# A change to a kernel

A Trainium2 kernel in raw Bass. Each change is traced through the code before it is run; then its result is given, and at the end why.

## The inputs

From the reference program:

~~~python
kernel_name = 'mk_sandwich_d2_jaxref_r8_b8f403'
~~~

The reference program's inputs, by name, type and shape:

~~~text
L0_attn_x: float32 [4, 1024, 128]
L0_attn_W_in: float32 [512, 128]
L0_attn_conv_w: float32 [256, 1, 3]
L0_attn_conv_b: float32 [256]
L0_attn_W_xproj: float32 [40, 256]
L0_attn_W_dt: float32 [256, 8]
L0_attn_b_dt: float32 [256]
L0_attn_A_log: float32 [256, 16]
L0_attn_D: float32 [256]
L0_attn_W_out: float32 [128, 256]
L0_ffn_gate_w: float32 [8, 128]
L0_ffn_W1: float32 [8, 128, 512]
L0_ffn_b1: float32 [8, 512]
L0_ffn_W2: float32 [8, 512, 128]
L0_ffn_b2: float32 [8, 128]
L0_ffn_sW1: float32 [128, 512]
L0_ffn_sb1: float32 [512]
L0_ffn_sW2: float32 [512, 128]
L0_ffn_sb2: float32 [128]
L1_attn_Wq: float32 [128, 512]
L1_attn_Wkv: float32 [128, 1024]
L1_attn_Wout: float32 [512, 128]
L1_attn_lambda_q1: float32 [32]
L1_attn_lambda_k1: float32 [32]
L1_attn_lambda_q2: float32 [32]
L1_attn_lambda_k2: float32 [32]
L1_attn_gamma: float32 [64]
L1_ffn_ln1_w: float32 [128]
L1_ffn_ln1_b: float32 [128]
L1_ffn_ln2_w: float32 [128]
L1_ffn_ln2_b: float32 [128]
L1_ffn_smha_sim: float32 [128, 8]
L1_ffn_smha_gates: float32 [8]
L1_ffn_q_proj: float32 [8, 128, 128]
L1_ffn_k_proj: float32 [8, 128, 128]
L1_ffn_v_proj: float32 [8, 128, 128]
L1_ffn_o_proj: float32 [8, 128, 128]
L1_ffn_moe_sim: float32 [128, 8]
L1_ffn_moe_gates: float32 [8]
L1_ffn_w1: float32 [8, 128, 128]
L1_ffn_w2: float32 [8, 128, 128]
~~~

## The kernel

This version passes the check below. Parts that the changes do not touch are left out, as marked.

~~~python
import math
from contextlib import ExitStack
import numpy as np
import concourse.bass as bass
from concourse import mybir
F32 = mybir.dt.float32
F16 = mybir.dt.float16
BF16 = mybir.dt.bfloat16
U32 = mybir.dt.uint32
ALU = mybir.AluOpType
ACT = mybir.ActivationFunctionType
AX = mybir.AxisListType.X
NB, T, C = 4, 1024, 128
NT = T // 128
LAMBDA_INIT = 0.8 - 0.6 * math.exp(-0.3)
PARAMS = {
    "x": (NB * T, C), "winT": (128, 512), "convw": (128, 2, 3), "convb": (128, 2),
    "wx": (128, 2, 104), "wdt": (8, 256), "bdt": (128, 2), "alog": (128, 2, 16), "dcol": (128, 2),
    "woT": (128, 2, 128),
    "gwT": (128, 8), "w1": (128, 9, 512), "b1": (128, 9, 4), "w2": (128, 9, 4, 128), "b2": (9, 128),
    "wqk": (128, 1024), "wv": (128, 512), "wout": (128, 4, 128), "lam": (4, 32), "gam": (128, 1),
    "lnp": (4, 128), "sims": (128, 2, 8), "gates": (2, 8),
# ... lines 23 to 25 left out
class Step:
    def __init__(self, queue, emit, after, sem=None):
        self.queue, self.emit, self.after, self.sem = queue, emit, after, sem
        self.awaited, self.count = False, 0
class Slot:
    def __init__(self, ap):
        self.ap, self.free = ap, []
class Ring:
    def __init__(self, aps):
        self.slots, self.n = [Slot(a) for a in aps], 0
    def take(self):
        s = self.slots[self.n % len(self.slots)]
        self.n += 1
        return s
def flat(xs):
    out = []
    for x in xs:
        if isinstance(x, (list, tuple)):
            out += flat(x)
        elif x is not None:
            out.append(x)
    return out
def program(nc, d, out, phases="MFAD"):
    ctx = ExitStack()
    with ctx:
        def sb(name, shape, dt=F32):
            return ctx.enter_context(nc.sbuf_tensor(name, shape, dt))[tuple(slice(None) for _ in shape)]
        def sem(name):
            return ctx.enter_context(nc.semaphore(name))
        ps = [ctx.enter_context(nc.psum_tensor(f"ps{i}", [128, 1024], F32)) for i in range(4)]
        bank = [Slot(ps[i // 2][:, 512 * (i % 2):512 * (i % 2) + 512]) for i in range(8)]
        queues = {q: [] for q in ("pe", "act", "dve", "pool", "sp")}
        own = {q: sem("s_" + q) for q in queues}
        def add(q, emit, *after, sem=None):
            s = Step(q, emit, flat(after), sem)
            for a in s.after:
                a.awaited = True
            queues[q].append(s)
            return s
        def mm(o, l, r, st, sp, *after):
            return add("pe", lambda e: e.matmul(o, l, r, start=st, stop=sp), *after)
        def tr(o, i, idn, *after):
            return add("pe", lambda e: e.transpose(o, i, idn), *after)
        def act(o, i, f, *after, bias=0.0, scale=1.0, acc=None):
            if f == ACT.Copy:
                return add("act", lambda e: e.activation(o, i, f, scale=scale), *after)
            return add("act", lambda e: e.activation(o, i, f, bias=bias, scale=scale, accum_out=acc), *after)
        def tt(o, a, b, op, *after, q="dve"):
            return add(q, lambda e: e.tensor_tensor(o, a, b, op), *after)
        def ts(o, a, s1, s2, op0, op1, *after, q="dve"):
            if op1 is None:
                return add(q, lambda e: e.tensor_scalar(o, a, s1, None, op0), *after)
            return add(q, lambda e: e.tensor_scalar(o, a, s1, s2, op0, op1), *after)
        def stt(o, a, s, b, op0, op1, *after):
            return add("dve", lambda e: e.scalar_tensor_tensor(out=o, in0=a, scalar=s, in1=b, op0=op0, op1=op1),
                       *after)
        def cp(o, a, *after, q="dve"):
            return add(q, lambda e: e.tensor_copy(o, a), *after)
        def red(o, a, op, *after, negate=False):
            return add("dve", lambda e: e.tensor_reduce(o, a, AX, op, negate=negate), *after)
        def recip(o, a, *after):
            return add("dve", lambda e: e.reciprocal(o, a), *after)
        def dma(o, i, s, *after, q="sp"):
            return add(q, lambda e: e.dma_start(o, i), *after, sem=s)
        def fill(o, v, *after, q="dve"):
            return add(q, lambda e: e.memset(o, v), *after)
        X = sb("X", [128, 32, 128])
        ident = sb("ident", [128, 128])
        iota8 = sb("iota8", [128, 8])
        tri = sb("tri", [128, 128])
        SEL = sb("sel", [128, 4096], BF16)
        sel = SEL[0:96, :].rearrange("p (n c) -> p n c", n=32)
        half = sb("half", [128, 3, 64])
        lnp = sb("lnp", [128, 4, 128])
        small = {}
        for k in ("convw", "convb", "wx", "bdt", "alog", "dcol", "gwT", "b1", "gam", "sims", "woT"):
            small[k] = sb(k, list(PARAMS[k]))
        wdt = sb("wdt", [104, 256])
        b2 = sb("b2", [9, 128])
# ... lines 105 to 107 left out
        BIG = sb("BIG", [128, 9216])
        WB = sb("WB", [128, 9216])
        s_x = [sem(f"s_x{b}") for b in range(NB)]
        s_c = sem("s_c")
        consts = []
        def load(dst, name, view=None):
            consts.append(dma(dst, d[name] if view is None else view, s_c))
        xin = d["x"].rearrange("(n p) c -> p n c", p=128)
        xload = [dma(X[:, 0:8, :], xin[:, 0:8, :], s_x[0])]
        load(ident[:, :], "ident")
        load(winT[:, :], "winT")
        for k in ("convw", "convb", "wx", "bdt", "alog", "dcol", "gwT", "b1", "gam", "sims", "woT"):
            ap = small[k]
            load(ap[tuple(slice(None) for _ in PARAMS[k])], k)
        load(wdt[96:104, :], "wdt")
        load(iota8[:, :], "iota8")
# ... lines 124 to 130 left out
        K = consts[-1]
        for b in range(1, NB):
            xload.append(dma(X[:, 8 * b:8 * b + 8, :], xin[:, 8 * b:8 * b + 8, :], s_x[b]))
        H0 = fill(half[:, 0, :], -0.5, q="pool")
        H1 = fill(half[:, 1, :], 0.5, q="pool")
        xtok = {b: [xload[b]] for b in range(NB)}
        st_ring = Ring([sb(f"st{i}", [128, 8, 10]) for i in range(4)])
        def layernorm(src, deps, dst, dst_free):
            n = len(src)
            s = st_ring.take()
            st, fr = s.ap, s.free
            a = [add("dve", (lambda j: lambda e: e.bn_stats(st[:, j, 0:6], src[j]))(j), deps[j], fr)
                 for j in range(n)]
            g = [add("dve", (lambda j: lambda e: e.bn_aggr(st[:, j, 6:8], st[:, j, 0:6]))(j), a[j])
                 for j in range(n)]
            e1 = ts(st[:, 0:n, 8:9], st[:, 0:n, 7:8], 1e-5, None, ALU.add, None, g[-1], q="pool")
            e2 = tt(st[:, 0:n, 9:10], st[:, 0:n, 8:9], half[:, 0, 0:n].rearrange("p (n o) -> p n o", o=1),
                    ALU.pow, e1, H0, q="pool")
            yield 3
            o = [ts(dst[j], src[j], st[:, j, 6:7], st[:, j, 9:10], ALU.subtract, ALU.mult, e2, dst_free)
                 for j in range(n)]
            s.free = [o[-1]]
            return o
        big = Ring([BIG[:, 1024 * i:1024 * i + 1024] for i in range(9)])
        ln_buf = Ring([sb(f"lnb{i}", [128, 8, 128]) for i in range(2)])
        xT_ring = Ring([sb(f"xT{i}", [128, 1024]) for i in range(2)])
        def transposes(src, deps, dstslot, banks, ev="act"):
            fr = dstslot.free
            toks = []
            n = len(src)
            for h in range((n + 3) // 4):
                bk = banks[h % len(banks)]
                m = min(4, n - 4 * h)
                t = [tr(bk.ap[:, 128 * j:128 * j + 128], src[4 * h + j], ident[:, :], deps[4 * h + j], K,
                        bk.free) for j in range(m)]
                o, i = dstslot.ap[:, 512 * h:512 * h + 128 * m], bk.ap[:, 0:128 * m]
                if ev == "act":
                    c = act(o, i, ACT.Copy, t[-1], fr)
                else:
                    c = cp(o, i, t[-1], fr)
                bk.free = [c]
                toks.append(c)
            return toks, t[-1]
        def tiles_of(b):
            return [X[:, 8 * b + j, :] for j in range(8)]
        def residual(src, deps, b, src_slots, q="dve"):
            s = ln_buf.take()
            o = yield from layernorm(src, deps, [s.ap[:, j, :] for j in range(8)], s.free)
            for sl in src_slots:
                sl.free = [o[-1]]
            r = tt(X[:, 8 * b:8 * b + 8, :], X[:, 8 * b:8 * b + 8, :], s.ap[:, :, :], ALU.add, o[-1], xtok[b], q=q)
            s.free = [r]
            xtok[b] = [r]
            return r
        MA = sb("MA", [128, 5 * 2048 + 2052])
        zs, uc, dl, du, yy = [MA[:, 2048 * i:2048 * i + 2048].rearrange("p (c t) -> p c t", c=2) for i in range(5)]
        up = MA[:, 10240:12292].rearrange("p (c t) -> p c t", c=2)
        aneg = sb("aneg", [128, 32])
        BC = sb("bc", [128, 3072], BF16)
        bc = BC[0:96, :].rearrange("p (k t) -> p k t", k=3)
        mfree = {k: [] for k in ("up", "zs", "uc", "dl", "du", "yy", "bc")}
        pad = [fill(up[:, c, k:k + 1], 0.0, q="pool") for c in range(2) for k in (0, 1025)][-1]
        a1 = act(aneg[:, :], small["alog"][:, :, :].rearrange("p c n -> p (c n)"), ACT.Exp, K)
        A_OK = ts(aneg[:, :], aneg[:, :], -1.0, None, ALU.mult, None, a1)
        S_OK = []
        for k in range(3):
            o, i = sel[32 * k:32 * k + 32, :, :], ident[32 * k:32 * k + 32, 32 * k:32 * k + 32].rearrange(
                "p (n o) -> p n o", o=1).to_broadcast([32, 32, 128])
            S_OK.append(cp(o, i, K) if k == 2 else act(o, i, ACT.Copy, K))
        done = set()
        def mamba(b):
            B = bank[0:4]
            s = ln_buf.take()
            o = yield from layernorm(tiles_of(b), [xtok[b]] * 8, [s.ap[:, j, :] for j in range(8)], s.free)
            yield 5
            xs = xT_ring.take()
            xt, last = transposes([s.ap[:, j, :] for j in range(8)], o, xs, B[0:2])
            s.free = [last]
            yield 2
            zt, ut = [], []
            k = 0
            for c in (2, 3, 0, 1):
                for h in range(2):
                    bk = B[k % 4]
                    k += 1
                    m = mm(bk.ap, winT[:, 128 * c:128 * c + 128], xs.ap[:, 512 * h:512 * h + 512], True, True,
                           xt[h], bk.free, K)
                    if c < 2:
                        t = act(up[:, c, 1 + 512 * h:513 + 512 * h], bk.ap, ACT.Copy, m, mfree["up"])
                        ut.append(t)
                    else:
                        t = act(zs[:, c - 2, 512 * h:512 * h + 512], bk.ap, ACT.Silu, m, mfree["zs"])
                        zt.append(t)
                    bk.free = [t]
                    yield 0.9
                xs.free = [m]
            cw, cb = small["convw"], small["convb"]
            cv = [big.take() for _ in range(2)]
            u = []
            for c in range(2):
                t = ts(cv[c].ap, up[:, c, 0:1024], cw[:, c, 0:1], cb[:, c:c + 1], ALU.mult, ALU.add,
                       ut[2 * c + 1], pad, cv[c].free)
                yield 1.2
                t = stt(cv[c].ap, up[:, c, 1:1025], cw[:, c, 1:2], cv[c].ap, ALU.mult, ALU.add, t)
                yield 1.2
                t = stt(cv[c].ap, up[:, c, 2:1026], cw[:, c, 2:3], cv[c].ap, ALU.mult, ALU.add, t)
                yield 1.2
                u.append(act(uc[:, c, :], cv[c].ap, ACT.Silu, t, mfree["uc"]))
                cv[c].free = [u[c]]
            mfree["up"] = [t]
            yield 1
            p0 = ps[0]
            for h in range(2):
                for c in range(2):
                    m = mm(p0[0:104, 512 * h:512 * h + 512], small["wx"][:, c, :], uc[:, c, 512 * h:512 * h + 512],
                           c == 0, c == 1, u[c], B[0].free, B[1].free)
                    yield 0.9
            r1 = big.take()
            rr = r1.ap[0:96, :]
            hi = cp(bc[:, 1, :], p0[0:96, :], m, mfree["bc"])
            dtb = big.take()
            dt = act(dtb.ap[96:104, :], p0[96:104, :], ACT.Copy, m, dtb.free)
            x1 = tt(rr, p0[0:96, :], bc[:, 1, :], ALU.subtract, hi, r1.free)
            B[0].free = B[1].free = [x1, dt]
            yield 2.2
            mid = cp(bc[:, 2, :], rr, x1)
            lo = tt(bc[:, 0, :], rr, bc[:, 2, :], ALU.subtract, mid)
            r1.free = [lo]
            yield 2
            f1 = cp(bc[32:64, 0, :], bc[32:64, 2, :], lo)
            bcok = [cp(bc[0:32, 0, :], bc[0:32, 1, :], f1)]
            dts = []
            vs, es = [], []
            for c in range(2):
# ... lines 265 to 271 left out
                t1 = act(v.ap, pp[:, :], ACT.Identity, m, v.free, bias=bd)
                t2 = act(e.ap, pp[:, :], ACT.Abs, m, e.free, bias=bd)
                bb[0].free = bb[1].free = [t2]
                vs.append((v, t1))
                es.append((e, t2))
                yield 2
            dtb.free = [m]
            yield 2
            es = [(e, act(e.ap, e.ap, ACT.Exp, t, scale=-1.0)) for e, t in es]
            us = [big.take() for _ in range(2)]
            ls = [big.take() for _ in range(2)]
            u1 = [ts(us[c].ap, es[c][0].ap, 1.0, None, ALU.add, None, es[c][1], us[c].free) for c in range(2)]
            ll = [act(ls[c].ap, us[c].ap, ACT.Ln, u1[c], ls[c].free) for c in range(2)]
            t = [stt(us[c].ap, us[c].ap, -1.0, es[c][0].ap, ALU.add, ALU.subtract, u1[c], ll[c])
                 for c in range(2)]
            yield 4
            for c in range(2):
                es[c][0].free = [t[c]]
            t = [tt(us[c].ap, ls[c].ap, us[c].ap, ALU.subtract, t[c]) for c in range(2)]
            for c in range(2):
                ls[c].free = [t[c]]
            dd = [stt(dl[:, c, :], vs[c][0].ap, 0.0, us[c].ap, ALU.max, ALU.add, t[c], vs[c][1], mfree["dl"])
                  for c in range(2)]
            yield 4
# ... lines 296 to 299 left out
            def row(n, k):
                for h in range(2):
                    m = mm(ps[k][:, 512 * h:512 * h + 512], sel[:, 16 * k + n, :], bc[:, 0, 512 * h:512 * h + 512],
                           True, True, bcok, S_OK, B[2 * k].free, B[2 * k + 1].free)
                return m
            def decay(n):
                da = [big.take() for _ in range(2)]
                return da, [act(da[c].ap, dl[:, c, :], ACT.Exp, dd[c], da[c].free, A_OK,
                                scale=aneg[:, 16 * c + n:16 * c + n + 1]) for c in range(2)]
            mb, mc, (da, ta) = row(0, 0), row(0, 1), decay(0)
            yield 2.4
            for n in range(16):
# ... lines 312 to 314 left out
                def scan(c):
                    o, a0 = db[c].ap, da[c].ap
                    return add("dve", lambda e: e.tensor_tensor_scan(o, a0, o, 0.0, ALU.mult, ALU.add),
                               ta[c], tb[c])
# ... lines 319 to 325 left out
                if n == 0:
                    th = [tt(yy[:, c, :], db[c].ap, ps[1][:, :], ALU.mult, mc, sc[c], mfree["yy"])
                          for c in range(2)]
                    yt = th
                    for c in range(2):
                        db[c].free = [th[c]]
                else:
                    th = [tt(db[c].ap, db[c].ap, ps[1][:, :], ALU.mult, mc, sc[c]) for c in range(2)]
                    yt = [tt(yy[:, c, :], yy[:, c, :], db[c].ap, ALU.add, th[c], yt[c], q="pool")
                          for c in range(2)]
                    for c in range(2):
                        db[c].free = [yt[c]]
                B[2].free = B[3].free = [th[1]]
                yield 2.2
                if n < 15:
                    mc = row(n + 1, 1)
            mfree["bc"], mfree["dl"], mfree["du"] = [mc], [ta[1]], [tb[1]]
            t = [stt(yy[:, c, :], uc[:, c, :], small["dcol"][:, c:c + 1], yy[:, c, :], ALU.mult, ALU.add, yt[c])
                 for c in range(2)]
            mfree["uc"] = [t[1]]
            yield 4
            t = [tt(yy[:, c, :], yy[:, c, :], zs[:, c, :], ALU.mult, t[c], zt) for c in range(2)]
            yield 2
            mfree["zs"] = [t[1]]
            deps = []
            for j in range(8):
                for c in range(2):
                    m = mm(ps[0][:, 128 * j:128 * j + 128], yy[:, c, 128 * j:128 * j + 128],
                           small["woT"][:, c, :], c == 0, c == 1, t[c], B[0].free, B[1].free)
                deps.append(m)
                if j % 2:
                    yield 0.9
            mfree["yy"] = [m]
            yield 2
            yield from residual([ps[0][:, 128 * j:128 * j + 128] for j in range(8)], [deps[3]] * 4 + [deps[7]] * 4, b, B[0:2])
            done.add(b)
            yield 8
        w1 = WB[:, 0:4608].rearrange("p (e f) -> p e f", e=9)
        w2 = WB[:, 4608:9216].rearrange("p (e f h) -> p e f h", e=9, f=4)
        HR = sb("HR", [128, 4096])
        OS = sb("OS", [128, 256])
        hr = Ring([HR[:, 512 * i:512 * i + 512] for i in range(8)])
        acc_r = Ring([sb(f"acc{i}", [128, 8, 128]) for i in range(1)])
        gbuf = Ring([sb(f"g{i}", [128, 8, 64]) for i in range(1)])
        gidx = Ring([sb(f"gi{i}", [128, 8, 8], U32) for i in range(2)])
        combT = sb("combT", [9, 1024])
        cfree = []
        def top2(lg, deps, out0, out1, mx, g8, free):
            gi = gidx.take()
            lt = []
            a = [add("dve", (lambda j: lambda e: e.max(mx[:, j, :], lg[:, j, :]))(j), deps, free)
                 for j in range(8)]
            lt = [add("dve", (lambda j: lambda e: e.max_index(gi.ap[:, j, :], mx[:, j, :], lg[:, j, :]))(j),
                      a[j], gi.free) for j in range(8)]
            f = cp(g8, gi.ap[:, :, :], lt)
            gi.free = [f]
            io = iota8[:, :].rearrange("p (o e) -> p o e", o=1).to_broadcast([128, 8, 8])
            r0 = tt(out0, io, g8[:, :, 0:1].to_broadcast([128, 8, 8]), ALU.is_equal, f, K)
            r1 = tt(out1, io, g8[:, :, 1:2].to_broadcast([128, 8, 8]), ALU.is_equal, f)
            return r0, r1, a
        UC = 1.1
        DC = 1.1
        def moe(b):
            MB, YB = bank[4:6], bank[6:8]
            while b not in done:
                yield 1
            s = ln_buf.take()
            o = yield from layernorm(tiles_of(b), [xtok[b]] * 8, [s.ap[:, j, :] for j in range(8)], s.free)
            yield 6
            xs = xT_ring.take()
            xt, last = transposes([s.ap[:, j, :] for j in range(8)], o, xs, MB)
            s.free = [last]
            yield 2
            bk = YB[0]
            for j in range(8):
                m = mm(bk.ap[:, 8 * j:8 * j + 8], xs.ap[:, 128 * j:128 * j + 128], small["gwT"][:, :], True, True,
                       xt, bk.free)
            gs = gbuf.take()
            g = gs.ap
            G = lambda i: g[:, :, 8 * i:8 * i + 8]
            lg = cp(G(0), bk.ap[:, 0:64].rearrange("p (j e) -> p j e", e=8), m, gs.free)
            bk.free = [lg]
            yield 2
            t0, t1, a = top2(G(0), lg, G(2), G(3), G(1), G(4), gs.free)
            r = tt(G(5)[:, :, 0:1], G(1)[:, :, 1:2], G(1)[:, :, 0:1], ALU.subtract, a)
            r = act(G(5)[:, :, 1:2], G(5)[:, :, 0:1], ACT.Exp, r)
            yield 3
            r1 = ts(G(5)[:, :, 2:3], G(5)[:, :, 1:2], 1.0, None, ALU.add, None, r)
            r2 = recip(G(5)[:, :, 3:4], G(5)[:, :, 2:3], r1)
            r3 = tt(G(5)[:, :, 4:5], G(5)[:, :, 3:4], G(5)[:, :, 1:2], ALU.mult, r2)
            c1 = tt(G(2), G(2), G(5)[:, :, 3:4].to_broadcast([128, 8, 8]), ALU.mult, r2, t0)
            c2 = tt(G(3), G(3), G(5)[:, :, 4:5].to_broadcast([128, 8, 8]), ALU.mult, r3, t1)
            c3 = tt(G(6), G(2), G(3), ALU.add, c1, c2)
            c4 = fill(G(7), 1.0, gs.free)
            comb = g[:, :, 48:57]
            for h in range(2):
                bk = YB[h]
                for j in range(4):
                    m = tr(bk.ap[0:9, 128 * j:128 * j + 128], comb[:, 4 * h + j, :], ident[:, :], c3, c4, bk.free)
                ct = act(combT[:, 512 * h:512 * h + 512], bk.ap[0:9, :], ACT.Copy, m, cfree)
                bk.free = [ct]
            yield 2
            ac = acc_r.take()
            accs = [None] * 8
            plan = [(h, e) for h in range(2) for e in (8, 0, 1, 2, 3, 4, 5, 6, 7)]
            def down(k):
                h, e = plan[k]
                hs, bk = hid.pop(k), YB[k % 2]
                for j in range(4):
                    o = bk.ap[:, 128 * j:128 * j + 128]
                    if e == 8:
                        mm(o, combT[:, 512 * h + 128 * j:512 * h + 128 * j + 128], b2[:, :], True, False, ct,
                           bk.free)
                    for f in range(4):
                        m = mm(o, hs[f][0].ap[:, 128 * j:128 * j + 128], w2[:, e, f, :], f == 0 and e != 8, f == 3,
                               hs[f][1], bk.free)
                    if j < 3:
                        yield DC
                for f in range(4):
                    hs[f][0].free = [m]
                got[k] = m
            def combine(k):
                h, e = plan[k]
                bk, m = YB[k % 2], got[k]
                if e == 8:
                    t = act(ac.ap[:, 4 * h:4 * h + 4, :], bk.ap.rearrange("p (j c) -> p j c", c=128), ACT.Copy,
                            m, ac.free)
                    for j in range(4):
                        accs[4 * h + j] = t
                else:
                    for j in range(4):
                        J = 4 * h + j
                        t = accs[J] = stt(ac.ap[:, J, :], bk.ap[:, 128 * j:128 * j + 128],
                                          G(6)[:, J, e:e + 1], ac.ap[:, J, :], ALU.mult, ALU.add, m, accs[J], c3)
                bk.free = [t]
            hid, got = {}, {}
            for k, (h, e) in enumerate(plan + [(None, None)] * 2):
                if k < 18:
                    hid[k] = []
                    for f in range(4):
                        bk = MB[f % 2]
                        m = mm(bk.ap, w1[:, e, 128 * f:128 * f + 128], xs.ap[:, 512 * h:512 * h + 512], True, True,
                               xt[h], bk.free, W_F)
                        hb = hr.take()
                        t = act(hb.ap, bk.ap, ACT.Gelu, m, hb.free, bias=small["b1"][:, e, f:f + 1])
                        bk.free = [t]
                        hid[k].append((hb, t))
                        yield UC
                    xs.free = [m]
                if k > 1:
                    combine(k - 2)
                if 1 <= k <= 18:
                    yield from down(k - 1)
                yield DC
            md = got[17]
            cfree[:] = [md]
            yield from residual([ac.ap[:, j, :] for j in range(8)], accs, b, [ac])
            gs.free = [accs[-1]]
            yield 6
        WA = {}
        wqk = WB[:, 0:1024]
        wv = WB[:, 1024:1536]
        wout = WB[:, 1536:2048].rearrange("p (c n) -> p c n", c=4)
        lsc = sb("lsc", [128, 8])
        def attention_setup():
            j1 = tt(BIG[:, 0:32], lam[:, 0, :], lam[:, 1, :], ALU.mult, K, [s.free for s in big.slots])
            j2 = tt(BIG[:, 32:64], lam[:, 2, :], lam[:, 3, :], ALU.mult)
            r1 = red(lsc[:, 0:1], BIG[:, 0:32], ALU.add, j1)
            r2 = red(lsc[:, 1:2], BIG[:, 32:64], ALU.add, j2)
            x = act(lsc[:, 2:4], lsc[:, 0:2], ACT.Exp, r1, r2)
            y = tt(lsc[:, 4:5], lsc[:, 3:4], lsc[:, 2:3], ALU.subtract, x)
            z = ts(lsc[:, 5:6], lsc[:, 4:5], -LAMBDA_INIT, None, ALU.add, None, y)
            w = ts(wout, wout, small["gam"][:, 0:1], 1.0 - LAMBDA_INIT, ALU.mult, ALU.mult, WA["w"])
            WA["lam"], WA["wout"] = z, w
            WA["free"] = [r1, r2]
        def score_operands(b, g):
            xs, xt = WA["x", b]
            st = WA["stack"].take()
            st.ready = []
            for w in range(2):
                hl = WA["hl"].take()
                hi, lo = hl.ap[:, 0, :], hl.ap[:, 1, :]
                tl = []
                sc = 32 ** -0.5 if w == 0 else 1.0
                for h in range(2):
                    bk = WA["ob"].take()
                    m = mm(bk.ap, wqk[:, 512 * w + 128 * g:512 * w + 128 * g + 128],
                           xs.ap[:, 512 * h:512 * h + 512], True, True, xt[h], bk.free, WA["w"])
                    t1 = act(hi[:, 512 * h:512 * h + 512], bk.ap, ACT.Copy, m, hl.free, scale=sc)
                    yield
                    t2 = stt(lo[:, 512 * h:512 * h + 512], bk.ap, sc, hi[:, 512 * h:512 * h + 512], ALU.mult,
                             ALU.subtract, t1)
                    bk.free = [t2]
                    tl += [t1, t2]
                    if h == 0:
                        yield
                for hh in range(4):
                    for r in range(3):
                        part = lo if r == 2 - w else hi
                        dm = dma(st.ap[32 * r:32 * r + 32, w, hh, :], part[32 * hh:32 * hh + 32, :],
                                 WA["dsem"][st.k][w], tl, st.free)
                hl.free = [dm]
                st.ready.append(dm)
                yield
            V = WA["V"].take()
            V.ready = []
            for h in range(2):
                bk = WA["ob"].take()
                for j in range(4):
                    m = mm(bk.ap[:, 128 * j:128 * j + 128], xs.ap[:, 512 * h + 128 * j:512 * h + 128 * j + 128],
                           wv[:, 128 * g:128 * g + 128], True, True, xt, bk.free)
                t = act(V.ap[:, 4 * h:4 * h + 4, :], bk.ap.rearrange("p (j n) -> p j n", j=4), ACT.Copy, m, V.free)
                bk.free = [t]
                V.ready.append(t)
                yield
                if h == 0:
                    yield
            if g == 3:
                xs.free = [m]
            WA["ops", b, g] = (st, V)
        def attention_norm(b):
            s = ln_buf.take()
            src = tiles_of(b)
            sr = st_ring.take()
            st, fr = sr.ap, sr.free
            a = []
            for j in range(8):
                a.append(add("dve", (lambda j: lambda e: e.bn_stats(st[:, j, 0:6], src[j]))(j), xtok[b], fr))
            yield
            g = [add("dve", (lambda j: lambda e: e.bn_aggr(st[:, j, 6:8], st[:, j, 0:6]))(j), a[j])
                 for j in range(8)]
            e1 = ts(st[:, :, 8:9], st[:, :, 7:8], 1e-5, None, ALU.add, None, g[-1], q="pool")
            e2 = tt(st[:, :, 9:10], st[:, :, 8:9], half[:, 0, 0:8].rearrange("p (n o) -> p n o", o=1),
                    ALU.pow, e1, H0, q="pool")
            yield
# ... lines 561 to 581 left out
            def at(u, g):
                yield u
                for _ in g:
                    yield 0
# ... lines 586 to 599 left out
            def a0(i):
                sq = WA["sq"].take()
                q[i] = [sq, tt(sq.ap, o[:, i, :], o[:, i, :], ALU.mult, ot[i], sq.free, q="pool")]
            def a1(i):
                rb = WA["rb"].take()
                sq, t = q[i]
                t = red(rb.ap[:, 0, :], sq.ap.rearrange("p (h d) -> p h d", d=64), ALU.add, t, rb.free)
                sq.free = [t]
                t = ts(rb.ap[:, 1, :], rb.ap[:, 0, :], 1.0 / 64, None, ALU.mult, None, t, q="pool")
                t = tt(rb.ap[:, 2, :], rb.ap[:, 1, :], half[:, 1, 0:8], ALU.pow, t, H1, q="pool")
                t = ts(rb.ap[:, 3, :], rb.ap[:, 2, :], 1e-8, None, ALU.add, None, t, q="pool")
                q[i] = [rb, t]
            def a2(i):
                rb, t = q[i]
                t = recip(rb.ap[:, 4, :], rb.ap[:, 3, :], t)
                t = tt(o[:, i, :].rearrange("p (h d) -> p h d", d=64), o[:, i, :].rearrange("p (h d) -> p h d", d=64),
                       rb.ap[:, 4, :].rearrange("p (h o) -> p h o", o=1).to_broadcast([128, 8, 64]), ALU.mult, t)
                rb.free = [t]
                q[i] = t
            def a3(i):
                os = WA["oT"].take()
                bk = WA["ob"].take()
                for c in range(4):
                    x = tr(bk.ap[:, 128 * c:128 * c + 128], o[:, i, 128 * c:128 * c + 128], ident[:, :], q[i], bk.free)
                tk = act(os.ap, bk.ap, ACT.Copy, x, os.free)
                bk.free = [tk]
                q[i] = [os, tk, x]
            def a4(i):
                os, tk, x = q[i]
                bk = WA["ob"].take()
                for c in range(4):
                    m = mm(bk.ap[:, 0:128], os.ap[:, 128 * c:128 * c + 128], wout[:, c, :], c == 0, c == 3, tk,
                           WA["wout"], bk.free)
                os.free = [m]
                deps.append(act(y.ap[:, i, :], bk.ap[:, 0:128], ACT.Copy, m, y.free))
                bk.free = [deps[-1]]
                q[i] = x
# ... lines 637 to 656 left out
        def attention():
# ... lines 658 to 678 left out
            def sums(n):
                r, q = rec[n], rec[n - 1]
                L = r["L"].ap
                r["r"] = q["r"] = recip(L[:, 8:12], L[:, 4:8], r["e"], q["e"])
                c = tt(L[:, 12:14], L[:, 4:6], L[:, 10:12], ALU.mult, r["r"], q="pool")
                r["c"] = q["c"] = ts(L[:, 14:16], L[:, 12:14], lsc[:, 5:6], None, ALU.mult, None, c, WA["lam"],
                                     q="pool")
            def difference(n):
                r = rec[n]
                L, P, pp = r["L"].ap, r["P"], n % 2
                a, z, c = P[0].ap, P[1].ap, L[:, 14 + pp:15 + pp]
                x = ts(z[:, W:1024], z[:, W:1024], c, None, ALU.mult, None, r["c"], q="pool")
                x = tt(a[:, W:1024], a[:, W:1024], z[:, W:1024], ALU.add, x, q="pool")
                y = stt(a[:, 0:W], z[:, 0:W], c, a[:, 0:W], ALU.mult, ALU.add, r["c"])
                P[1].free = [x, y]
                r["D"] = [y] * (W // 128) + [x] * (8 - W // 128)
            def turn(n):
                r = rec[n]
                D = r["P"][0].ap
                dt_ = r["DT"] = WA["DT"].take()
                for k in range(8):
                    x = tr(ps[2][:, 128 * k:128 * k + 128], D[:, 128 * k:128 * k + 128], ident[:, :], r["D"][k],
                           bank[4].free, bank[5].free)
                e = act(dt_.ap, ps[2][:, :], ACT.Copy, x, dt_.free)
                bank[4].free = bank[5].free = [e]
                r["tk"] = e
                r["P"][0].free = [x]
            def weigh(n):
                b, g, i, pp = units[n]
                r = rec[n]
                V = r["V"]
                ob = bank[6]
                for k in range(8):
                    y = mm(ob.ap[64 * pp:64 * pp + 64, 0:128], V.ap[:, k, 64 * pp:64 * pp + 64],
                           r["DT"].ap[:, 128 * k:128 * k + 128], k == 0, k == 7, r["tk"], V.ready, ob.free)
                r["DT"].free = [y]
                r["y"] = y
                V.free = [y]
            def gather(n):
                os = WA["os"].take()
                e = act(os.ap, bank[6].ap[:, 0:128], ACT.Copy, rec[n]["y"], rec[n - 1]["y"], os.free)
                bank[6].free = [e]
                rec[n]["os"] = (os, e)
# ... lines 722 to 743 left out
            N = len(units)
            W, TL = 768, 4
# ... lines 746 to 748 left out
            def advance(n):
                nonlocal want
                if want is None or want > n:
                    return False
                want = next(prep, None)
                return True
            def tail(odd):
                if not extra:
                    return
                b, g, (i, ob) = extra[0]
                if settled[b] <= i and i or (ob and not odd):
                    return
                v = next(g, None)
                if v is None:
                    extra.pop(0)
                else:
                    extra[0][2] = v
# ... lines 766 to 803 left out
        WD = {}
# ... lines 805 to 820 left out
        lsq = sb("lsq", [128, 64])
        def affine_ln(src, deps, w, dst, free):
            o = yield from layernorm(src, deps, [dst[:, j, :] for j in range(8)], free)
            wb = lnp[:, w:w + 1, :].to_broadcast([128, 8, 128])
            bb = lnp[:, w + 1:w + 2, :].to_broadcast([128, 8, 128])
            t = tt(dst, dst, wb, ALU.mult, o, K)
            return tt(dst, dst, bb, ALU.add, t)
        def gating(n1, dep, n1T, dT, which, bk, gs, scratch):
            g = gs.ap
            G = lambda i: g[:, :, 8 * i:8 * i + 8]
# ... lines 831 to 862 left out
        OFF = 20
        YQ = 0.9
        YA = 1.0
        YO = 0.9
        YM = 0.8
        def soft(b, k):
            R = WD["stream"][k]
# ... lines 870 to 884 left out
                def scaled(e):
                    sc = R["sc"].take()
                    ss = tt(sc.ap.rearrange("p (j c) -> p j c", c=128), n1.ap[:, 4 * h:4 * h + 4, :],
                            rw[:, 4 * h:4 * h + 4, e:e + 1].to_broadcast([128, 4, 128]), ALU.mult, rt, t1, sc.free,
                            q="pool")
                    sT = R["sT"].take()
                    tk, last = transposes([sc.ap[:, 128 * j:128 * j + 128] for j in range(4)], [ss] * 4, sT, [B[3]])
                    sc.free = [last]
                    return sT, tk
# ... lines 894 to 918 left out
            def scores(i):
                w = 128 * (i + 1)
                for h in range((w + 511) // 512):
                    ww = min(512, w - 512 * h)
                    m = mm(S0[:, 512 * h:512 * h + ww], q1.ap[:, 128 * i:128 * i + 128],
                           k1.ap[:, 512 * h:512 * h + ww], True, True, qk, b0.free, b1.free)
                return m
            rl = {}
            def weighed(i):
                z = ts(n1.ap[:, i, :], B[3].ap[:, 0:128], L[:, 24 + i:25 + i], None, ALU.mult, None, y, rl[i])
                B[3].free = [z]
                atk.append(z)
# ... lines 931 to 958 left out
            R["Lfree"] = [atk[-1]]
            xt, last = transposes(n1t, atk, xs, B[0:2])
            n1.free = [last]
            yield 1
            ht = [None] * 8
            om = {}
            for j in range(9):
                if j < 8:
                    pp = (S0, S1)[j % 2]
                    c0, c1 = B[2 * (j % 2):2 * (j % 2) + 2]
                    for h in range(2):
                        om[j] = mm(pp[:, 512 * h:512 * h + 512], xs.ap[:, 128 * j:128 * j + 128],
                                   wo3[:, 4 * h:4 * h + 4, :].rearrange("p e c -> p (e c)"), True, True, xt, c0.free,
                                   c1.free)
                        yield YO
# ... lines 974 to 979 left out
                for e in range(8):
                    t = stt(hs.ap[:, j, :], pp[:, 128 * e:128 * e + 128], rw[:, j, e:e + 1], hs.ap[:, j, :], ALU.mult,
                            ALU.add, m, t)
                c0.free = c1.free = [t]
                ht[j] = t
            xs.free = [m]
            gs.free = [t]
            t1 = yield from affine_ln(hst, ht, 2, n1.ap, n1.free)
            yield 3
            xt, last = transposes(n1t, [t1] * 8, xs, B[0:2])
            rw, rt = yield from gating(n1.ap, t1, xs.ap, xt, 1, B[2], gs, big.take())
            n1.free = [rt, last]
            yield 3
            accs = list(ht)
            plan = [(h, e) for h in range(2) for e in range(8)]
            hid, got = {}, {}
            for k in range(18):
                if k < 16:
                    h, e = plan[k]
                    bk = B[k % 2]
                    m = mm(bk.ap, w13[:, e, :], xs.ap[:, 512 * h:512 * h + 512], True, True, xt[h], bk.free)
                    hb = hr.take()
                    th = act(hb.ap, bk.ap, ACT.Gelu, m, hb.free)
                    bk.free = [th]
                    hid[k] = (hb, th)
                    xs.free = [m]
                if k > 1:
                    h, e = plan[k - 2]
                    bk = B[2 + k % 2]
                    for j in range(4):
                        J = 4 * h + j
                        accs[J] = t = stt(hs.ap[:, J, :], bk.ap[:, 128 * j:128 * j + 128], rw[:, J, e:e + 1],
                                          hs.ap[:, J, :], ALU.mult, ALU.add, got[k - 2], accs[J], rt, t1)
                    bk.free = [t]
                yield YM
                if 1 <= k <= 16:
                    h, e = plan[k - 1]
                    bk = B[2 + (k - 1) % 2]
                    hb, th = hid.pop(k - 1)
                    for j in range(4):
                        m2 = mm(bk.ap[:, 128 * j:128 * j + 128], hb.ap[:, 128 * j:128 * j + 128], w23[:, e, :], True,
                                True, th, bk.free)
                    hb.free = [m2]
                    got[k - 1] = m2
                yield YM
            gs.free = [accs[-1]]
            yield from residual(hst, accs, b, [hs])
            outs.append(dma(ov[:, 8 * b:8 * b + 8, :], X[:, 8 * b:8 * b + 8, :], s_o, xtok[b]))
            yield 3
        def run(g):
            for _ in g:
                pass
        def chain(*gs):
            for g in gs:
                yield from g
        def merge(*streams):
            live = [[t0, i, g] for i, (t0, g) in enumerate(streams)]
            while live:
                s = min(live)
                c = next(s[2], None)
                if c is None:
                    live.remove(s)
                else:
                    s[0] += c
        W_F = None
        w_sem = sem("w_sem")
        if "F" in phases:
            dma(WB[:, 0:4608], d["w1"].rearrange("p e f -> p (e f)"), w_sem)
            W_F = dma(WB[:, 4608:9216], d["w2"].rearrange("p e f h -> p (e f h)"), w_sem)
        def barrier_tokens():
            return [q[-1] for k, q in queues.items() if k != "sp" and q]
        if "M" in phases and "F" in phases:
            merge((0, chain(*(mamba(b) for b in range(NB)))), (0, chain(*(moe(b) for b in range(NB)))))
        elif "M" in phases:
            run(chain(*(mamba(b) for b in range(NB))))
        elif "F" in phases:
            done.update(range(NB))
            run(chain(*(moe(b) for b in range(NB))))
        if "A" in phases:
            bt = barrier_tokens()
            w_sem2 = sem("w_sem2")
            dma(wqk, d["wqk"], w_sem2, bt)
            dma(wv, d["wv"], w_sem2)
            WA["w"] = dma(WB[:, 1536:2048], d["wout"].rearrange("p c n -> p (c n)"), w_sem2)
            WA["dsem"] = [[sem(f"dq{i}{j}") for j in range(2)] for i in range(2)]
            def sl(ap):
                s = Slot(ap)
                s.free = list(bt)
                return s
            def rg(aps):
                r = Ring([])
                r.slots = [sl(a) for a in aps]
                return r
            stv = [BIG[:, 4096 * i:4096 * i + 4096].bitcast(F16).rearrange("p (w h t) -> p w h t", w=2, h=4)
                   for i in range(2)]
            WA["stack"] = rg(stv)
            for i, x in enumerate(WA["stack"].slots):
                x.k = i
            WA["hl"] = rg([x.bitcast(F16).rearrange("p (a t) -> p a t", a=2)
                           for x in (BIG[:, 8192:9216], WB[:, 4096:5120])])
            WA["V"] = rg([WB[:, 2048 + 1024 * i:3072 + 1024 * i].rearrange("p (j n) -> p j n", j=8) for i in range(2)])
            WA["P"] = rg([WB[:, 6144 + 1024 * i:7168 + 1024 * i] for i in range(3)]
                         + [MA[:, 1024 * i:1024 * i + 1024] for i in range(3)]
                         + [SEL[:, 2048 * i:2048 * i + 2048].bitcast(F32) for i in range(2)]
                         + [WB[:, 5120:6144], BC[:, 0:2048].bitcast(F32)])
            WA["os"] = rg([OS[:, 128 * i:128 * i + 128] for i in range(2)])
            WA["DT"] = rg([MA[:, 3072 + 1024 * i:4096 + 1024 * i] for i in range(2)])
            WA["O"] = [sl(MA[:, 5120:9216].rearrange("p (i n) -> p i n", i=8)),
                       sl(HR[:, :].rearrange("p (i n) -> p i n", i=8))]
            WA["oT"] = rg([MA[:, 9216 + 512 * i:9728 + 512 * i] for i in range(2)])
            WA["sq"] = rg([MA[:, 10240 + 512 * i:10752 + 512 * i] for i in range(2)])
            WA["rb"] = rg([MA[:, 11264 + 40 * i:11304 + 40 * i].rearrange("p (a b) -> p a b", b=8) for i in range(3)])
            WA["l"] = rg([MA[:, 11904 + 16 * i:11920 + 16 * i] for i in range(8)])
            WA["ob"] = Ring([])
            WA["ob"].slots = [bank[7]]
            attention_setup()
            WA["stack"].slots[0].free += WA["free"]
            attention()
        if "D" in phases:
            bt = barrier_tokens()
            w_sem3 = sem("w_sem3")
            dma(WB[:, 0:3072], d["wqkv3"].rearrange("p a e h -> p (a e h)"), w_sem3, bt)
            dma(WB[:, 3072:4096], d["wo3"].rearrange("p e h -> p (e h)"), w_sem3)
            dma(WB[:, 4096:5120], d["w13"].rearrange("p e h -> p (e h)"), w_sem3)
            WD["w"] = dma(WB[:, 5120:6144], d["w23"].rearrange("p e h -> p (e h)"), w_sem3)
            def sl(ap):
                s = Slot(ap)
                s.free = list(bt)
                return s
            def rg(aps):
                r = Ring([])
                r.slots = [sl(a) for a in aps]
                return r
            for s in big.slots + hr.slots:
                s.free = s.free + list(bt)
            j8 = lambda ap: ap.rearrange("p (j c) -> p j c", c=128)
            big.slots = big.slots[0:2]
            at_ = lambda k: BIG[:, 1024 * k:1024 * k + 1024]
            WD["stream"] = []
            for k in range(2):
# ... lines 1120 to 1127 left out
                r["Lfree"] = bt
                r["xT"] = xT_ring.slots[k]
                WD["stream"].append(r)
            WD["P"] = rg([WB[:, 6144:7168], WB[:, 7168:8192]])
            WD["PT"] = rg([WB[:, 8192:9216], at_(6)])
            experts_setup()
            s_o = sem("s_o")
            ov = out.rearrange("(n p) c -> p n c", p=128)
            outs = []
            merge((0, chain(soft(0, 0), soft(2, 0))), (OFF, chain(soft(1, 1), soft(3, 1))))
        else:
            s_o = sem("s_o")
            ov = out.rearrange("(n p) c -> p n c", p=128)
# ... lines 1141 to 1151 left out
        def play(q, e):
            seen = {}
            for s in queues[q]:
# ... lines 1155 to 1164 left out
                if s.sem is not None:
                    ins.then_inc(s.sem, 16)
                elif s.awaited:
                    ins.then_inc(own[q], 1)
        @block.tensor
        def _(e):
            play("pe", e)
        @block.scalar
        def _(e):
            play("act", e)
        @block.vector
        def _(e):
            play("dve", e)
        @block.gpsimd
        def _(e):
            play("pool", e)
        @block.sync
        def _(e):
            play("sp", e)
            e.wait_ge(s_o, 16 * len(outs))
def layout(i):
    a = {k: np.asarray(v) for k, v in i.items()}
# ... lines 1187 to 1220 left out
def kernel(**inputs):
    import concourse.bacc as _bacc
    from concourse.bass_utils import run_bass_kernel_spmd as _run
    nc = _bacc.Bacc("TRN2", target_bir_lowering=False, num_devices=1)
    arrays = layout(inputs)
    d = {k: nc.dram_tensor(k + "_dram", v.shape, mybir.dt.from_np(v.dtype), kind="ExternalInput").ap()
         for k, v in arrays.items()}
    o = nc.dram_tensor("out_dram", (NB * T, C), F32, kind="ExternalOutput").ap()
    program(nc, d, o)
    r = _run(nc, [{k + "_dram": v for k, v in arrays.items()}], core_ids=[0])
    return r.results[0]["out_dram"].reshape(NB, T, C)
~~~

## The check

Each version is built for the chip and then run in the instruction-level simulator with its race detector on. The run must end, and the outputs must be finite and agree with the reference within bounds. A version can fail by a data race, a semaphore race, a deadlock, NaN or inf, wrong values, a read of memory that it has not written, or a refusal by the build. The simulator fills memory that was never written with NaN and refuses most reads of bytes that still belong to an earlier tile.

## Change 1, to the kernel above

~~~diff
--- before.py
+++ after.py
@@ -171,6 +171,28 @@
                 bk.free = [c]
                 toks.append(c)
             return toks, t[-1]
+        def split(hi, lo, src, scale, deps, free):
+            t1 = act(hi, src, ACT.Copy, deps, free, scale=scale)
+            return t1, stt(lo, src, scale, hi, ALU.mult, ALU.subtract, t1)
+        def transposes_split(src, deps, dst, free, banks):
+            toks = []
+            n = len(src)
+            for h in range((n + 3) // 4):
+                bk = banks[h % len(banks)]
+                m = min(4, n - 4 * h)
+                t = [tr(bk.ap[:, 128 * j:128 * j + 128], src[4 * h + j], ident[:, :], deps[4 * h + j], K,
+                        bk.free) for j in range(m)]
+                c = slice(512 * h, 512 * h + 128 * m)
+                t1, t2 = split(dst[:, 0, c], dst[:, 1, c], bk.ap[:, 0:128 * m], XS, t[-1], free)
+                bk.free = [t2]
+                toks.append([t1, t2])
+            return toks, t[-1]
+        def product(o, w, x, st, sp, *after):
+            mm(o, w[0], x[0], st, False, *after)
+            mm(o, w[0], x[1], False, False, *after)
+            return mm(o, w[1], x[0], False, sp, *after)
+        XS, WS = 16.0, 256.0
+        BACK = 1.0 / (XS * WS)
         def tiles_of(b):
             return [X[:, 8 * b + j, :] for j in range(8)]
         def residual(src, deps, b, src_slots, q="dve"):
@@ -360,7 +382,8 @@
             yield from residual([ps[0][:, 128 * j:128 * j + 128] for j in range(8)], [deps[3]] * 4 + [deps[7]] * 4, b, B[0:2])
             done.add(b)
             yield 8
-        w1 = WB[:, 0:4608].rearrange("p (e f) -> p e f", e=9)
+        w1 = WB[:, 0:4608].bitcast(F16).rearrange("p (a e f) -> p a e f", a=2, e=9)
+        gw = sb("gw", [128, 2, 8], F16)
         w2 = WB[:, 4608:9216].rearrange("p (e f h) -> p e f h", e=9, f=4)
         HR = sb("HR", [128, 4096])
         OS = sb("OS", [128, 256])
@@ -393,17 +416,19 @@
             o = yield from layernorm(tiles_of(b), [xtok[b]] * 8, [s.ap[:, j, :] for j in range(8)], s.free)
             yield 6
             xs = xT_ring.take()
-            xt, last = transposes([s.ap[:, j, :] for j in range(8)], o, xs, MB)
+            xp = xs.ap.bitcast(F16).rearrange("p (a t) -> p a t", a=2)
+            xt, last = transposes_split([s.ap[:, j, :] for j in range(8)], o, xp, xs.free, MB)
             s.free = [last]
             yield 2
             bk = YB[0]
             for j in range(8):
-                m = mm(bk.ap[:, 8 * j:8 * j + 8], xs.ap[:, 128 * j:128 * j + 128], small["gwT"][:, :], True, True,
-                       xt, bk.free)
+                c = slice(128 * j, 128 * j + 128)
+                m = product(bk.ap[:, 8 * j:8 * j + 8], (xp[:, 0, c], xp[:, 1, c]), (gw[:, 0, :], gw[:, 1, :]), True,
+                            True, xt, WF, bk.free)
             gs = gbuf.take()
             g = gs.ap
             G = lambda i: g[:, :, 8 * i:8 * i + 8]
-            lg = cp(G(0), bk.ap[:, 0:64].rearrange("p (j e) -> p j e", e=8), m, gs.free)
+            lg = ts(G(0), bk.ap[:, 0:64].rearrange("p (j e) -> p j e", e=8), BACK, None, ALU.mult, None, m, gs.free)
             bk.free = [lg]
             yield 2
             t0, t1, a = top2(G(0), lg, G(2), G(3), G(1), G(4), gs.free)
@@ -464,10 +489,11 @@
                     hid[k] = []
                     for f in range(4):
                         bk = MB[f % 2]
-                        m = mm(bk.ap, w1[:, e, 128 * f:128 * f + 128], xs.ap[:, 512 * h:512 * h + 512], True, True,
-                               xt[h], bk.free, W_F)
+                        c, x = slice(128 * f, 128 * f + 128), slice(512 * h, 512 * h + 512)
+                        m = product(bk.ap, (w1[:, 0, e, c], w1[:, 1, e, c]), (xp[:, 0, x], xp[:, 1, x]), True, True,
+                                    xt[h], bk.free, WF, W_F)
                         hb = hr.take()
-                        t = act(hb.ap, bk.ap, ACT.Gelu, m, hb.free, bias=small["b1"][:, e, f:f + 1])
+                        t = act(hb.ap, bk.ap, ACT.Gelu, m, hb.free, bias=small["b1"][:, e, f:f + 1], scale=BACK)
                         bk.free = [t]
                         hid[k].append((hb, t))
                         yield UC
@@ -1044,7 +1070,15 @@
         W_F = None
         w_sem = sem("w_sem")
         if "F" in phases:
-            dma(WB[:, 0:4608], d["w1"].rearrange("p e f -> p (e f)"), w_sem)
+            w1d = d["w1"].rearrange("p e f -> p (e f)")
+            dma(HR[:, :], w1d[:, 0:4096], w_sem)
+            last = dma(acc_r.slots[0].ap.rearrange("p j c -> p (j c)")[:, 0:512], w1d[:, 4096:4608], w_sem)
+            WF = []
+            for e in range(9):
+                src = hr.slots[e].ap if e < 8 else acc_r.slots[0].ap.rearrange("p j c -> p (j c)")[:, 0:512]
+                WF += split(w1[:, 0, e, :], w1[:, 1, e, :], src, WS, last, None)
+                (hr.slots[e] if e < 8 else acc_r.slots[0]).free = [WF[-1]]
+            WF += split(gw[:, 0, :], gw[:, 1, :], small["gwT"][:, :], WS, K, None)
             W_F = dma(WB[:, 4608:9216], d["w2"].rearrange("p e f h -> p (e f h)"), w_sem)
         def barrier_tokens():
             return [q[-1] for k, q in queues.items() if k != "sp" and q]
~~~

### Trace

1. Hunks in the diff's order.
 - `split(hi, lo, src, scale, deps, free)`: a ScalarE Copy into a high half, then a VectorE `stt` into a low half. `transposes_split`: PE transposes into `banks`, split into an fp16 pair. `product`: three matmuls in one accumulation group. Constants XS=16, WS=256, BACK=1/4096.
 - `w1` becomes an fp16 view `[128, 2, 9, 512]` of `WB[:, 0:4608]`; new tile `gw` `[128, 2, 8]` fp16.
 - `moe`, front: `xp`, an fp16 view of an `xT_ring` slot; gate logits through `product`; eviction scaled by BACK.
 - `moe`, loop: the up projection through `product`, with `WF, W_F` awaited and Gelu scaled by BACK.
 - Load: `w1` now arrives in `HR` and in the first 512 columns of the `acc0` slot, by two DMAs on `w_sem`. Nine splits fill `w1`, one fills `gw`; the `w2` DMA stays third on `w_sem`.

2. Do the shapes fit? 4608 fp32 columns give 9216 fp16, and 2·9·512 = 9216. A 1024-column fp32 slot gives 2048 fp16, and 2·1024 = 2048. `HR` is 4096 columns, and slot e covers 512e to 512e+511: expert 0 lies at 0, expert 4 at 2048, expert 7 at 3584. Expert 8 is `w1d[:, 4096:4608]`, 512 columns, in the `acc0` slot, which holds 1024. `gw` adds 32 bytes per partition. The sizes agree.

3. Are the new operands legal? The stationary operand is fp16 `w1[:, 0, e, c]`, 128 columns; the moving operand is fp16 `xp[:, 0, x]`, 512 columns. The output is fp32 in one bank of 512. For the gate the moving operand is `gw[:, 0, :]`, 8 columns. In `split`, `stt` has at most one PSUM input (`src`); `hi` and `lo` are in SBUF, so no narrow write goes to PSUM. The passing `score_operands` shows the same kind of Copy and `stt` pair, with an fp16 result. No refusal is visible here.

4. Could accumulation go wrong? `product` issues start=True, then False, False. For the gate, eight groups share `YB[0]`: group 0 finishes its three matmuls before group 1's start clears the bank's written bits. As the Trainium skill's page "PSUM — Partial Sum Buffer" says, that clears bits and not data, so finished columns 0 to 7 keep their sums. Group 7 ends at column 63 and `m` is its last matmul. Only one group is open at a time, so sums survive.

5. Does the arithmetic return to scale? The pairs hold 16·x and 256·w, so each product is 4096 times too large. `lg` multiplies by BACK, and Gelu applies `scale=BACK` before the unscaled bias, since an activation computes func(scale·in + bias). Normalised x times 16 is far below fp16's maximum. The missing lo·lo term is about 2^-22 relative. Values are plausible if the bytes arrive.

6. Are the ring hand-overs ordered? In `transposes_split` the Copy waits `t[-1], free`; `stt` waits for the Copy; `bk.free = [t2]` therefore covers both PSUM readers. Both `t1` and `t2` go into `toks`, so matmuls wait for both halves. `xs.free = [m]` takes the last matmul of `product`, and PE matmuls complete in program order. For the staging buffers, `hr.slots[e].free = [WF[-1]]` is the `stt` that read last, after its Copy. Gelu's write waits `hb.free`, and the first bias copy into `ac` waits `ac.free`. These reuses hold.

7. Does every reader of `w1` and `gw` wait for its writer? The gate names `WF`, the up projection names `WF, W_F`. `WF` is bound in `program` before `merge` runs the generators. `gw`'s split waits `K`, the last constant load, so `gwT` has arrived. That chain is complete, provided that the staging data was there when split began.

8. What does `last` guarantee? The SP queue holds, in order:
 - D1: `dma(HR[:, :], w1d[:, 0:4096], w_sem)`
 - D2: `last = dma(acc_r..., w1d[:, 4096:4608], w_sem)`
 - D3: `W_F = dma(WB[:, 4608:9216], ..., w_sem)`

 None carries an `after` token, so SP issues D3 straight behind D2. `play` gives each `ins.then_inc(s.sem, 16)`. The totals are 16, 32 and 48. The count assigned to `last` is in left-out lines; as the second step on `w_sem`, its running total is 32.

9. Can 32 be reached by other increments? The Trainium skill's page "DMA: Bandwidth & Descriptors" says that a DMA's 16 comes as separate increments from engines that finish independently, and that a wait on a shared semaphore can pass early when a later DMA's increments fill the count. It also says that DMAs on one issuing engine do not complete in order. With D1 at 10, D2 at 14 and D3 at 8 the total is 32: the wait passes with part of `HR` and `acc0` not landed. The Copy of expert 0 could then read `hr.slots[0]` while D1 still writes it.

10. Does something close this? D3's destination, `WB[:, 4608:9216]`, is disjoint from `w1`, and its emission has no token on `WF`. Python order puts D3 after the splits, but they sit on the ACT and DVE queues while D3 sits on SP; this makes no SP wait. The other printed semaphores differ: `s_c` is waited through `K = consts[-1]`, `s_x` is one per batch, and `w_sem2` and `w_sem3` are waited through their last DMA. The old `w_sem` was awaited only at its end, 48, where every increment is needed. Repeated use of `dsem` is held by `st.free`. Now 32 is a middle value with a third DMA free to contribute. The suspicion stands.

11. Could the build stop earlier, or a deadlock form? ACT waits SP's DMAs, DVE waits ACT, and PE waits `WF`; nothing on SP before D3 waits on these. No cycle appears. The bodies of the left-out `play` and count lines are not relied on beyond the 16 per DMA that is printed.

12. Weighing: shapes, scaling, PSUM groups and slot reuse hold. The fault is the middle wait on `w_sem`, present on every schedule because D3 is issued unconditionally behind D2. The data race on `HR` is its consequence; the ambiguous wait itself comes first. The forecast is that the race detector reports a semaphore race on `w_sem`.

Verdict before the run: it fails with a semaphore race (chance of passing: 8 in 100).

### Result

The version failed with a semaphore race.

~~~text
SemaphoreRace: Activation (I-12412) waits for semaphore $110 w_sem >= 32, which can be met by SP (I-25983) (incremented it to 16), SP (I-25984) (incremented it to 32) and also by SP (I-25984) (incremented it to 32), SP (I-25985) (incremented it to 48): on hardware the wait may pass after either.
~~~

## Trying a fix

Steps 8 to 10 found this fault. SP (I-25983), SP (I-25984) and SP (I-25985) are D1, D2 and D3, taking `w_sem` to 16, 32 and 48. Activation (I-12412) waits for 32, which D3 can help to fill. D3 needs a semaphore of its own, so that 32 becomes the final total.

~~~diff
--- before.py
+++ after.py
@@ -1080,5 +1080,5 @@
                 (hr.slots[e] if e < 8 else acc_r.slots[0]).free = [WF[-1]]
             WF += split(gw[:, 0, :], gw[:, 1, :], small["gwT"][:, :], WS, K, None)
-            W_F = dma(WB[:, 4608:9216], d["w2"].rearrange("p e f h -> p (e f h)"), w_sem)
+            W_F = dma(WB[:, 4608:9216], d["w2"].rearrange("p e f h -> p (e f h)"), sem("w2_sem"))
         def barrier_tokens():
             return [q[-1] for k, q in queues.items() if k != "sp" and q]
~~~

With D3 on `w2_sem`, only D1 and D2 raise `w_sem`, so a wait for 32 needs all their increments. The up projection waits for `WF` and for `W_F`, now 16 on `w2_sem`, and later `down` matmuls follow it on PE. One more semaphore is used, and likely the left-out code counts per semaphore, as `w_sem2` suggests. The remaining risk is a hidden fault in the split arithmetic or in space, which steps 2 to 6 make unlikely. Chance of passing: 88 in 100.

The patched version passed the check.

The pass confirms that `w2_sem` removes the reported race and that nothing behind it fails the check; the patched version was not run on a chip. The patch cures the fault and gives up no overlap and no part of the change, at the cost of one semaphore. Making D3 wait on `WF` should also order it, at the cost of that overlap. The forecast's remark on left-out counting was a guess, marked as likely.

## Why change 1 failed

A wait for a count identifies the DMAs that it was meant for only if no other increment can help to reach that count, or if the other increment is ordered after the wait or after the counted ones. The message shows the rule broken, and the Trainium skill's DMA page gives the hardware reason. By that page a chip is exposed too: the first Copies could read stale `HR` or `acc0` bytes (not run). Before the change, `w_sem` was awaited only at its final total, which protected these lines.

The trace in hindsight. The forecast was right. Steps 8 to 10 decided it: totals 16, 32, 48, a wait at the middle value, and no token between the splits and the third DMA. The sum in step 9 recounts correctly, and step 12 expected the detector to name `w_sem`, as it did.

One remark in step 10 is false: before the change `w_sem` carried two DMAs, so the end at which it was awaited was 32, not 48. The point made there, that the old wait needed every increment, stands. Step 1 has a related slip: the `w2` DMA does not stay third on `w_sem`, since it was second before the change and becomes third by it.

Step 8 took the value 32 from order on the queue, since the counting lines are left out; the message confirms it. Step 3 leaned on a passing neighbour for the fp16 pair. The patched version passed with the lines of steps 2 to 7 unchanged, which bears out their legality, scaling and slot reuse, in the simulator only.

To carry over. When a semaphore is awaited at less than its final total, check whether each increment that the wait does not count is ordered after the wait or after the increments that it does count. If one is ordered after neither, that total does not identify which DMAs have landed.
